# A change to a kernel

A Trainium2 kernel in Tile. Each change is traced through the code before it is run; then its result is given, and at the end why.

## The inputs

The reference program's inputs, by name, type and shape:

~~~text
x: float32 [4, 256, 256]
ctx_1024: float32 [4, 4096, 256]
L0_xattn_Wq: float32 [256, 256]
L0_xattn_bq: float32 [256]
L0_xattn_Wk: float32 [256, 256]
L0_xattn_bk: float32 [256]
L0_xattn_Wv: float32 [256, 256]
L0_xattn_bv: float32 [256]
L0_xattn_Wh: float32 [256, 256]
L0_xattn_bh: float32 [256]
L0_attn_Wqkv: float32 [256, 768]
L0_attn_bqkv: float32 [768]
L0_attn_Wout: float32 [256, 256]
L0_attn_bout: float32 [256]
L0_attn_omega: float32 [2, 16, 16, 32]
L0_attn_quad_nodes: float32 [2]
L0_attn_quad_weights: float32 [2]
L0_ffn_w_gate: int32 [768, 256]
L0_ffn_w_up: int32 [768, 256]
L0_ffn_w_down: int32 [256, 768]
~~~

## The kernel

This version passes the check below.

~~~python
import itertools
from contextlib import ExitStack
import numpy as np
import concourse.bass as bass
import concourse.tile as tile
from concourse import mybir
from concourse._compat import with_exitstack
from concourse.masks import make_identity
F32 = mybir.dt.float32
AF = mybir.ActivationFunctionType
ALU = mybir.AluOpType
AX = mybir.AxisListType
PSUM = bass.MemoryType.PSUM
ET = mybir.EngineType
P = 128
B, T, D = 4, 256, 256
S = 4096
H, HD = 16, 16
KC = D // P
NT = B * T // P
NQ = H // 4
CH = 512
NCH = S // CH
KT = CH // P
VW = H * (HD + 1) + 16
VP = 8 * (HD + 1) + 16
R, M = 2, 32
HID = 768
NH = HID // P
LN_EPS = 1e-5
@with_exitstack
def perceiver_layer(
    ctx: ExitStack, tc: tile.TileContext,
    x, ctxT, wqP, bqP, wkP, bkP, wvP, bvP, whT, bh,
    wqkv, bqkv, wout, bout, omega, nodes, weights, w_gate, w_up, w_down,
    out,
):
    nc = tc.nc
    const = ctx.enter_context(tc.tile_pool(name="const", bufs=1))
    def load(src, shape, name, dtype=F32, queue=None, pool=const):
        t = pool.tile(shape, dtype, tag=name, name=name)
        (queue or nc.scalar).dma_start(out=t, in_=src)
        return t
    xr = const.tile([P, NT, D], F32, tag="xr", name="xr")
    for t in range(NT):
        nc.scalar.dma_start(out=xr[:, t, :], in_=x[t * P : (t + 1) * P, :])
    wq_sb = load(wqP, [P, KC, NQ * P], "wq_sb")
    bq_sb = load(bqP, [P, NQ], "bq_sb")
    bk_sb = const.tile([P, KC], F32, tag="bk_sb", name="bk_sb")
    for q in range(NQ):
        for j in range(4):
            h = 4 * (q % 2) + j
            nc.gpsimd.dma_start(
                out=bk_sb[h * HD : (h + 1) * HD, q // 2 : q // 2 + 1],
                in_=bkP[32 * j + 1 : 32 * j + 1 + HD, q : q + 1],
            )
    bv_sb = load(bvP.partition_broadcast(P), [P, VW], "bv_sb")
    wh_sb = load(whT, [P, KC, D], "wh_sb")
    bh_sb = load(bh.partition_broadcast(P), [P, D], "bh_sb")
    wqkv_sb = load(wqkv, [P, KC, 3 * D], "wqkv_sb")
    bqkv_sb = load(bqkv.partition_broadcast(P), [P, 3 * D], "bqkv_sb")
    om_sb = load(omega, [P, 2, P], "om_sb")
    nod = load(nodes, [P, 1], "nod")
    wei = load(weights, [P, 1], "wei")
    wout_sb = load(wout, [P, KC, D], "wout_sb")
    bout_sb = load(bout.partition_broadcast(P), [P, D], "bout_sb")
    ident = const.tile([P, P], F32, tag="ident", name="ident")
    make_identity(nc, ident)
    eps = const.tile([P, 1], F32, tag="eps", name="eps")
    nc.gpsimd.memset(eps, LN_EPS)
    def layernorm(z, tiles, pool):
        n = len(tiles)
        mv = pool.tile([P, n, 2], F32, tag="ln_mv", name="ln_mv")
        for i, t in enumerate(tiles):
            st = pool.tile([P, 6], F32, tag="ln_st", name="ln_st")
            nc.vector.bn_stats(st, xr[:, t, :])
            nc.vector.bn_aggr(mv[:, i, :], st)
        rs = pool.tile([P, n], F32, tag="ln_rs", name="ln_rs")
        nc.scalar.activation(rs, mv[:, :, 1], AF.Sqrt, bias=eps)
        nc.vector.reciprocal(rs, rs)
        for i, t in enumerate(tiles):
            nc.vector.tensor_scalar(
                z[:, t, :], xr[:, t, :], mv[:, i, 0:1], rs[:, i : i + 1], ALU.subtract, ALU.mult
            )
    def transposed(dst, src, psum, tag):
        n = src.shape[1] // P
        ps = psum.tile([P, n, P], F32, tag=tag, name="tr")
        for k in range(n):
            nc.tensor.transpose(ps[:, k, :], src[:, k * P : (k + 1) * P], ident)
        nc.scalar.copy(dst, ps)
    cross_attention(tc, xr, ctxT, wq_sb, bq_sb, wkP, bk_sb, wvP, bv_sb, wh_sb, bh_sb,
                    ident, layernorm, transposed)
    late = ctx.enter_context(tc.tile_pool(name="late", bufs=1))
    ints = [
        load(src, shape, name, mybir.dt.int32, nc.sync, late)
        for src, shape, name in (
            (w_gate, [P, KC, HID], "wg_i"), (w_up, [P, KC, HID], "wu_i"), (w_down, [P, NH, D], "wd_i"))
    ]
    work = ctx.enter_context(tc.tile_pool(name="work", bufs=2))
    sq2s = late.tile([P, 1], F32, tag="sq2s", name="sq2s")
    nc.vector.tensor_scalar(sq2s, nod, 0.0, 2.0, ALU.max, ALU.mult)
    nc.scalar.activation(sq2s, sq2s, AF.Sqrt)
    fac = late.tile([P, 1], F32, tag="fac", name="fac")
    nc.vector.tensor_scalar(fac, wei, 0.0, 1.0 / M, ALU.max, ALU.mult)
    mask = late.tile([P, 3, P], F32, tag="mask", name="mask")
    nc.gpsimd.memset(mask, 1.0)
    for i in (0, 2):
        nc.gpsimd.affine_select(
            out=mask[:, i, :], in_=mask[:, i, :], compare_op=ALU.is_ge, fill=0.0, base=0,
            pattern=[[1, P]], channel_multiplier=-1,
        )
    z = late.tile([P, NT, D], F32, tag="z", name="z")
    zT = late.tile([P, KC, B * T], F32, tag="zT", name="zT")
    qkT = late.tile([P, 4, B * T], F32, tag="qkT", name="qkT")
    va = late.tile([P, NT, H, HD + 1], F32, tag="va", name="va")
    nc.gpsimd.memset(va[:, :, :, HD : HD + 1], 1.0)
    qk = late.tile([P, NT, 2 * D], F32, tag="qk", name="qk")
    nrm = late.tile([P, NT, 2 * H], F32, tag="nrm", name="nrm")
    att = late.tile([P, NT, D], F32, tag="att", name="att")
    with tc.tile_pool(name="ps_q", bufs=2, space=PSUM) as ps_q:
        layernorm(z, range(NT), work)
        for t in range(NT):
            ts = slice(t * P, (t + 1) * P)
            transposed(zT[:, :, ts], z[:, t, :], ps_q, "tr")
            pqk = ps_q.tile([P, 2 * D], F32, tag="pqk", name="pqk")
            pv = ps_q.tile([P, D], F32, tag="pv", name="pv")
            for ps, cols in ((pqk, slice(0, 2 * D)), (pv, slice(2 * D, 3 * D))):
                for k in range(KC):
                    nc.tensor.matmul(
                        ps, lhsT=zT[:, k, ts], rhs=wqkv_sb[:, k, cols], start=k == 0, stop=k == KC - 1
                    )
            nc.vector.tensor_tensor(qk[:, t, :], pqk, bqkv_sb[:, : 2 * D], ALU.add)
            nc.vector.tensor_tensor(
                va[:, t, :, :HD], pv.rearrange("p (h d) -> p h d", d=HD),
                bqkv_sb[:, 2 * D :].rearrange("p (h d) -> p h d", d=HD), ALU.add,
            )
            sq = work.tile([P, 2 * D], F32, tag="sq", name="sq")
            nc.gpsimd.tensor_tensor(sq, qk[:, t, :], qk[:, t, :], ALU.mult)
            nc.vector.tensor_reduce(nrm[:, t, :], sq.rearrange("p (h d) -> p h d", d=HD), AX.X, ALU.add)
        nc.scalar.activation(nrm, nrm, AF.Sqrt)
        nc.vector.tensor_scalar(nrm, nrm, 1e-12, None, ALU.max)
        nc.vector.reciprocal(nrm, nrm)
        for t in range(NT):
            qkn = work.tile([P, 2 * D], F32, tag="qkn", name="qkn")
            nc.vector.tensor_tensor(
                qkn.rearrange("p (h d) -> p h d", d=HD),
                qk[:, t, :].rearrange("p (h d) -> p h d", d=HD),
                nrm[:, t, :].unsqueeze(2).to_broadcast([P, 2 * H, HD]), ALU.mult,
            )
            transposed(qkT[:, :, t * P : (t + 1) * P], qkn, ps_q, "tr")
    with tc.tile_pool(name="ps_f", bufs=4, space=PSUM) as ps_f, \
            tc.tile_pool(name="ps_a", bufs=2, space=PSUM) as ps_a, \
            tc.tile_pool(name="ps_o", bufs=2, space=PSUM) as ps_o:
        def features(pair):
            rows = slice(32 * (pair % 4), 32 * (pair % 4) + 32)
            got = []
            for s in range(2):
                f = work.tile([P, B * T], F32, tag=f"f{s}", name=f"f{s}")
                for c in range(B * T // 512):
                    cs = slice(c * 512, (c + 1) * 512)
                    ps = ps_f.tile([P, 512], F32, tag="pf", name="pf")
                    nc.tensor.matmul(
                        ps, lhsT=om_sb[rows, pair // 4, :], rhs=qkT[rows, 2 * s + pair // 4, cs],
                        start=True, stop=True,
                    )
                    nc.vector.tensor_scalar(f[:, cs], ps, sq2s, nod, ALU.mult, ALU.subtract)
                nc.gpsimd.tensor_scalar(f, f, 20.0, -20.0, ALU.min, ALU.max)
                nc.scalar.activation(f, f, AF.Exp)
                if s == 1:
                    nc.vector.tensor_scalar(f, f, fac, None, ALU.mult)
                got.append(f)
            return got
        def attend(pair, qf, kf):
            po = ps_o.tile([P, NT, 2, HD + 1], F32, tag="po", name="po")
            for b in range(B):
                ats = []
                for j in range(2):
                    rows = slice(64 * j, 64 * j + 64)
                    t0 = b * T
                    pa = ps_a.tile([P, 3, P], F32, tag="pa", name="pa")
                    nc.tensor.matmul(
                        pa[:, 0:2, :], lhsT=kf[rows, t0 : t0 + P], rhs=qf[rows, t0 : t0 + T],
                        start=True, stop=True,
                    )
                    nc.tensor.matmul(
                        pa[:, 2, :], lhsT=kf[rows, t0 + P : t0 + T], rhs=qf[rows, t0 + P : t0 + T],
                        start=True, stop=True,
                    )
                    at = work.tile([P, 3, P], F32, tag="at", name="at", bufs=4)
                    nc.vector.tensor_tensor(at, pa, mask, ALU.mult)
                    ats.append(at)
                for j, at in enumerate(ats):
                    h = 2 * pair + j
                    nc.tensor.matmul(
                        po[:, 2 * b, j, :], lhsT=at[:, 0, :], rhs=va[:, 2 * b, h, :], start=True, stop=True
                    )
                    for i in range(2):
                        nc.tensor.matmul(
                            po[:, 2 * b + 1, j, :], lhsT=at[:, 1 + i, :], rhs=va[:, 2 * b + i, h, :],
                            start=i == 0, stop=i == 1,
                        )
            den = work.tile([P, NT, 2], F32, tag="den", name="den")
            nc.vector.tensor_scalar(den, po[:, :, :, HD], 1e-6, None, ALU.max)
            nc.vector.reciprocal(den, den)
            nc.vector.tensor_tensor(
                att[:, :, 2 * pair * HD : 2 * (pair + 1) * HD].rearrange("p t (j d) -> p t j d", d=HD),
                po[:, :, :, :HD], den.unsqueeze(3).to_broadcast([P, NT, 2, HD]), ALU.mult,
            )
        ready = features(0)
        for pair in range(H // 2):
            following = features(pair + 1) if pair + 1 < H // 2 else None
            attend(pair, *ready)
            ready = following
    wg, wu, wd = (
        late.tile(list(w.shape), F32, tag=f"w{i}", name=f"w{i}") for i, w in enumerate(ints)
    )
    for w, w_i in zip((wg, wu, wd), ints):
        nc.vector.tensor_scalar(w, w_i, 1.0 / 127.0, None, ALU.mult)
    with tc.tile_pool(name="ps_t", bufs=1, space=PSUM) as ps_t, \
            tc.tile_pool(name="ps_y", bufs=2, space=PSUM) as ps_y, \
            tc.tile_pool(name="ps_g", bufs=2, space=PSUM) as ps_g:
        for t in range(NT):
            oT = work.tile([P, KC, P], F32, tag="oT", name="oT")
            transposed(oT, att[:, t, :], ps_t, "tr")
            py = ps_y.tile([P, D], F32, tag="py", name="py")
            for k in range(KC):
                nc.tensor.matmul(py, lhsT=oT[:, k, :], rhs=wout_sb[:, k, :], start=k == 0, stop=k == KC - 1)
            y = work.tile([P, D], F32, tag="y", name="y")
            nc.vector.tensor_tensor(y, py, bout_sb, ALU.add)
            nc.gpsimd.tensor_tensor(xr[:, t, :], xr[:, t, :], y, ALU.add)
        for half in range(2):
            tiles = range(half * NT // 2, (half + 1) * NT // 2)
            layernorm(z, tiles, work)
            for t in tiles:
                transposed(zT[:, :, t * P : (t + 1) * P], z[:, t, :], ps_t, "tr")
        for half in range(2):
            tok = slice(half * 512, (half + 1) * 512)
            hT = work.tile([P, NH, 512], F32, tag="hT", name="hT")
            for n in range(NH):
                ns = slice(n * P, (n + 1) * P)
                pg = ps_g.tile([P, 512], F32, tag="pg", name="pg")
                pu = ps_g.tile([P, 512], F32, tag="pu", name="pu")
                for ps, w in ((pg, wg), (pu, wu)):
                    for k in range(KC):
                        nc.tensor.matmul(ps, lhsT=w[:, k, ns], rhs=zT[:, k, tok], start=k == 0, stop=k == KC - 1)
                sg = work.tile([P, 512], F32, tag="sg", name="sg")
                nc.scalar.activation(sg, pg, AF.Silu)
                nc.vector.tensor_tensor(hT[:, n, :], sg, pu, ALU.mult)
            for i in range(4):
                t = half * 4 + i
                pd = ps_y.tile([P, D], F32, tag="py", name="pd")
                for n in range(NH):
                    nc.tensor.matmul(
                        pd, lhsT=hT[:, n, i * P : (i + 1) * P], rhs=wd[:, n, :], start=n == 0, stop=n == NH - 1
                    )
                o = work.tile([P, D], F32, tag="o", name="o")
                nc.vector.tensor_tensor(o, pd, xr[:, t, :], ALU.add)
                nc.sync.dma_start(out=out[t * P : (t + 1) * P, :], in_=o)
def cross_attention(tc, xr, ctxT, wq_sb, bq_sb, wkP, bk_sb, wvP, bv_sb, wh_sb, bh_sb,
                    ident, layernorm, transposed):
    nc = tc.nc
    NU = B * NQ
    NR = 2 * S // (2 * P)
    LEAD = 4
    with ExitStack() as st:
        big = st.enter_context(tc.tile_pool(name="big", bufs=1))
        cpool = st.enter_context(tc.tile_pool(name="cpool", bufs=4))
        upool = st.enter_context(tc.tile_pool(name="upool", bufs=2))
        qT = big.tile([P, NQ, B * T], F32, tag="qT", name="qT")
        kts = [[big.tile([P, S], F32, tag=f"kt{i}{j}", name="kt") for j in range(2)] for i in range(2)]
        vs = [
            [big.tile([P, KT, VP], F32, tag=f"v{i}_{c}", name="v") for c in range(NCH)] for i in range(2)
        ]
        negs = [big.tile([P, 2, 4, 32], F32, tag=f"neg{i}", name="neg") for i in range(2)]
        wk_sb = big.tile([P, KC, D], F32, tag="wk_sb", name="wk_sb")
        wv_sb = big.tile([P, KC, D], F32, tag="wv_sb", name="wv_sb")
        with tc.tile_pool(name="wide", bufs=1) as wide:
            wk = wide.tile([P, KC, H, 32], F32, tag="wk", name="wk")
            nc.sync.dma_start(out=wk, in_=wkP.rearrange("p k (h r) -> p k h r", r=32))
            wv = wide.tile([P, KC, VW], F32, tag="wv", name="wv")
            nc.sync.dma_start(out=wv, in_=wvP)
            for k in range(KC):
                nc.vector.tensor_copy(
                    wk_sb[:, k, :].rearrange("p (h d) -> p h d", d=HD), wk[:, k, :, 1 : 1 + HD]
                )
                nc.vector.tensor_copy(
                    wv_sb[:, k, :].rearrange("p (h d) -> p h d", d=HD),
                    wv[:, k, : H * (HD + 1)].rearrange("p (h e) -> p h e", e=HD + 1)[:, :, :HD],
                )
        with tc.tile_pool(name="ln1", bufs=2) as ln1, tc.tile_pool(name="ps_i", bufs=2, space=PSUM) as ps_i:
            z = ln1.tile([P, NT, D], F32, tag="z1", name="z1", bufs=1)
            zT = ln1.tile([P, KC, B * T], F32, tag="zT1", name="zT1", bufs=1)
            layernorm(z, range(NT), ln1)
            for t in range(NT):
                transposed(zT[:, :, t * P : (t + 1) * P], z[:, t, :], ps_i, "tr")
            for c in range(B * T // 512):
                cs = slice(c * 512, (c + 1) * 512)
                for q in range(NQ):
                    ps = ps_i.tile([P, 512], F32, tag="pq", name="pq")
                    for k in range(KC):
                        nc.tensor.matmul(
                            ps, lhsT=wq_sb[:, k, q * P : (q + 1) * P], rhs=zT[:, k, cs],
                            start=k == 0, stop=k == KC - 1,
                        )
                    nc.vector.tensor_scalar(qT[:, q, cs], ps, bq_sb[:, q : q + 1], None, ALU.add)
        for i in range(2):
            for kt in kts[i]:
                nc.gpsimd.memset(kt, 0.0)
                for j in range(4):
                    nc.gpsimd.memset(kt[32 * j : 32 * j + 1, :], 1.0)
            for v in vs[i]:
                nc.gpsimd.memset(v, 1.0)
            nc.gpsimd.memset(negs[i], 0.0)
        small = st.enter_context(tc.tile_pool(name="small", bufs=2))
        epool = st.enter_context(tc.tile_pool(name="epool", bufs=2))
        ps_t = st.enter_context(tc.tile_pool(name="ps_t", bufs=3, space=PSUM))
        ps_m = st.enter_context(tc.tile_pool(name="ps_m", bufs=3, space=PSUM))
        ps_v = st.enter_context(tc.tile_pool(name="ps_v", bufs=1, space=PSUM))
        ps_x = st.enter_context(tc.tile_pool(name="ps_x", bufs=1, space=PSUM))
        items = [(what, p, c) for p in range(2 * B) for what in "kv" for c in range(NCH)]
        contexts = []
        loads = iter(items)
        def load_context():
            for _, p, c in itertools.islice(loads, 1):
                t = cpool.tile([P, KC, CH], F32, tag="ctx", name="ctx")
                nc.sync.dma_start(out=t, in_=ctxT[p // 2, c])
                contexts.append(t)
        def context(p, c):
            load_context()
            return contexts.pop(0)
        for _ in range(3):
            load_context()
        def key(p, c):
            m, x = p % 2, context(p, c)
            pk = ps_x.tile([P, CH], F32, tag="x", name="pk")
            for k in range(KC):
                nc.tensor.matmul(
                    pk, lhsT=wk_sb[:, k, m * P : (m + 1) * P], rhs=x[:, k, :],
                    start=k == 0, stop=k == KC - 1,
                )
            ku = upool.tile([P, CH], F32, tag="ku", name="ku")
            nc.scalar.activation(ku, pk, AF.Identity, bias=bk_sb[:, m : m + 1])
            for h in range(8):
                r0 = 32 * (h % 4) + 1
                nc.sync.dma_start(
                    out=kts[p % 2][h // 4][r0 : r0 + HD, c * CH : (c + 1) * CH],
                    in_=ku[h * HD : (h + 1) * HD, :],
                )
        def value(p, c):
            m, x = p % 2, context(p, c)
            pv = ps_x.tile([P, KT, P], F32, tag="x", name="pv")
            for i in range(KT):
                for k in range(KC):
                    nc.tensor.matmul(
                        pv[:, i, :], lhsT=x[:, k, i * P : (i + 1) * P], rhs=wv_sb[:, k, m * P : (m + 1) * P],
                        start=k == 0, stop=k == KC - 1,
                    )
            nc.scalar.copy(
                vs[p % 2][c][:, :, : 8 * (HD + 1)].rearrange("p t (h d) -> p t h d", d=HD + 1)[:, :, :, :HD],
                pv.rearrange("p t (h d) -> p t h d", d=HD),
            )
        mxs, qas, pavs, es, rows_of = {}, {}, {}, {}, {}
        def maxima(s):
            u, w = divmod(s, NR)
            b, q = divmod(u, NQ)
            c, i = divmod(w // 2, 2)
            if w == 0:
                mxs[u] = small.tile([P, 2, 4, NCH], F32, tag="mx", name="mx")
            kt, mx = kts[u // 2 % 2][u % 2], mxs[u]
            t0 = b * T + i * P
            heads = (2, 3) if w % 2 == 0 else (0, 1)
            pms = [ps_m.tile([P, CH], F32, tag="pm", name="pm") for _ in heads]
            def products():
                for j, pm in zip(heads, pms):
                    rows = slice(32 * j, 32 * j + 32)
                    nc.tensor.matmul(
                        pm, lhsT=qT[rows, q, t0 : t0 + P], rhs=kt[rows, c * CH : (c + 1) * CH],
                        start=True, stop=True,
                    )
            def reduce():
                for j, pm in zip(heads, pms):
                    nc.vector.tensor_reduce(mx[:, i, j, c : c + 1], pm, AX.X, ALU.max)
            return products, reduce
        def shift(u):
            b, q = divmod(u, NQ)
            neg = negs[u % 2]
            nc.vector.tensor_reduce(neg[:, :, :, 0], mxs.pop(u), AX.X, ALU.max, negate=True)
            def turn():
                pn = ps_x.tile([P, T], F32, tag="x", name="pn")
                for i in range(2):
                    nc.tensor.transpose(
                        pn[:, i * P : (i + 1) * P], neg[:, i].rearrange("p j r -> p (j r)"), ident
                    )
                qas[u] = small.tile([P, T], F32, tag="qa", name="qa")
                nc.vector.tensor_tensor(qas[u], pn, qT[:, q, b * T : (b + 1) * T], ALU.add)
            return turn
        def scores(r):
            u, w = divmod(r, NR)
            n, g = divmod(w, 2)
            kt, qa = kts[u // 2 % 2][u % 2], qas[u]
            pts = [ps_t.tile([P, 2, T], F32, tag="pt", name="pt") for _ in range(2)]
            def products(i):
                for j, pt in enumerate(pts):
                    rows = slice(32 * (2 * g + j), 32 * (2 * g + j) + 32)
                    ks = slice((2 * n + i) * P, (2 * n + i + 1) * P)
                    nc.tensor.matmul(pt[:, i, :], lhsT=kt[rows, ks], rhs=qa[rows, :], start=True, stop=True)
            def exps():
                for j, pt in enumerate(pts):
                    e = epool.tile([P, 2, T], F32, tag=f"e{2 * g + j}", name=f"e{2 * g + j}")
                    nc.scalar.activation(e, pt, AF.Exp, scale=0.25)
                    es[r // 2, 2 * g + j] = e
            return products, exps
        def product(n, i):
            u, w = divmod(n, NR // 2)
            q = u % NQ
            if w == 0 and i == 0:
                pavs[u] = ps_v.tile([P, T], F32, tag="pav", name="pav")
            t = 2 * w + i
            v = vs[u // 2 % 2][t // KT]
            for h in range(4):
                c0 = (4 * (q % 2) + h) * (HD + 1)
                nc.tensor.matmul(
                    pavs[u][32 * h : 32 * h + 32, :], lhsT=v[:, t % KT, c0 : c0 + 32],
                    rhs=es[n, h][:, i, :], start=t == 0, stop=t == S // P - 1,
                )
            if i == 1:
                for h in range(4):
                    del es[n, h]
        def finish(u):
            b, q = divmod(u, NQ)
            av = small.tile([P, T], F32, tag="av", name="av")
            def copy():
                nc.vector.tensor_copy(av, pavs.pop(u))
            def normalise():
                if q % 2 == 0:
                    rows_of[b] = small.tile([P, D], F32, tag="xo", name="xo")
                xo = rows_of[b]
                pt = ps_x.tile([P, 2, 4, 32], F32, tag="x", name="pt_x")
                for i in range(2):
                    nc.tensor.transpose(
                        pt[:, i].rearrange("p j r -> p (j r)"), av[:, i * P : (i + 1) * P], ident
                    )
                rd = small.tile([P, 2, 4], F32, tag="rd", name="rd")
                nc.vector.reciprocal(rd, pt[:, :, :, HD])
                on = small.tile([P, 2, 4, HD], F32, tag="on", name="on")
                nc.vector.tensor_tensor(
                    on, pt[:, :, :, :HD], rd.unsqueeze(3).to_broadcast([P, 2, 4, HD]), ALU.mult
                )
                bias = bv_sb[:, 4 * q * (HD + 1) : 4 * (q + 1) * (HD + 1)].rearrange("p (h e) -> p h e", e=HD + 1)
                for i in range(2):
                    nc.gpsimd.tensor_tensor(on[:, i], on[:, i], bias[:, :, :HD], ALU.add)
                for i in range(2):
                    for j in range(4):
                        r0 = 64 * (q % 2) + 16 * j + 8 * i
                        nc.sync.dma_start(
                            out=xo[r0 : r0 + 8, :].rearrange("a (r d) -> a r d", d=HD),
                            in_=on[:, i, j, :],
                        )
            def turn():
                oT = small.tile([P, KC, P], F32, tag="oT1", name="oT1")
                px = ps_x.tile([P, KC, P], F32, tag="x", name="px")
                for k in range(KC):
                    nc.tensor.transpose(px[:, k, :], rows_of[b][:, k * P : (k + 1) * P], ident)
                nc.vector.tensor_copy(oT, px)
                rows_of[b] = oT
            def project():
                t, oT = 2 * b + q // 2, rows_of.pop(b)
                py = ps_x.tile([P, D], F32, tag="x", name="py1")
                for k in range(KC):
                    nc.tensor.matmul(
                        py, lhsT=oT[:, k, :], rhs=wh_sb[:, k, :], start=k == 0, stop=k == KC - 1
                    )
                y = small.tile([P, D], F32, tag="y1", name="y1")
                nc.vector.tensor_tensor(y, py, bh_sb, ALU.add)
                nc.gpsimd.tensor_tensor(xr[:, t, :], xr[:, t, :], y, ALU.add)
            return [copy, normalise] + ([turn, project] if q % 2 == 1 else [])
        with tc.manual_schedule(engines={ET.PE, ET.Activation, ET.DVE, ET.SP}):
            for c in range(NCH):
                key(0, c)
            for s in range(NR + LEAD):
                products, reduce = maxima(s)
                products()
                reduce()
                if s % 4 == 1 and s < NR:
                    value(0, s // 4)
                if s == NR - 1:
                    turn = shift(0)
            turn()
            after = {}
            for r in range(NU * NR + 2):
                u, w = divmod(r, NR)
                if r < NU * NR:
                    products, exps = scores(r)
                    s = r + NR + LEAD
                    more = maxima(s) if s < NU * NR else None
                    products(0)
                    if more:
                        more[0]()
                    products(1)
                    exps()
                    if more:
                        more[1]()
                if r >= 2:
                    product(r // 2 - 1, r % 2)
                if w == 1 and u > 0:
                    pieces = finish(u - 1)
                    pieces[0]()
                    for at, piece in zip((5, 17, 21), pieces[1:]):
                        after[r + at] = piece
                if r >= NU * NR:
                    continue
                if w == NR - LEAD - 1 and u + 1 < NU:
                    after[r + 2] = shift(u + 1)
                if w % 4 == 3:
                    p = u // 2 + 1
                    if p < 2 * B:
                        (key if u % 2 == 0 else value)(p, w // 4)
                if r in after:
                    after.pop(r)()
            for r in sorted(after):
                after.pop(r)()
def _heads_apart(w, ones):
    out = np.zeros((H, 32) + w.shape[1:], w.dtype)
    out[:, 1 : 1 + HD] = w.reshape((H, HD) + w.shape[1:])
    if ones:
        out[:, 0] = 1
    return out.reshape((H * 32,) + w.shape[1:])
def _rows(w):
    return w.reshape(-1, P, w.shape[-1]).transpose(1, 0, 2)
def _laid_out(x, ctx_1024, p):
    f32 = np.float32
    wv = np.zeros((VW, D), f32)
    bv = np.zeros((VW,), f32)
    wv[: H * (HD + 1)].reshape(H, HD + 1, D)[:, :HD] = p["xattn_Wv"].reshape(H, HD, D)
    bv[: H * (HD + 1)].reshape(H, HD + 1)[:, :HD] = p["xattn_bv"].reshape(H, HD)
    bv[: H * (HD + 1)].reshape(H, HD + 1)[:, HD] = 1
    om = np.zeros((2, 4, 2, HD, 2, R, M), f32)
    by_head = p["attn_omega"].transpose(1, 2, 0, 3).reshape(2, 4, 2, HD, R, M)
    for j in range(2):
        om[:, :, j, :, j] = by_head[:, :, j]
    per_feature = lambda v: np.tile(np.repeat(v, M), 2).reshape(P, 1)
    return {
        "x": x.reshape(B * T, D),
        "ctxT": ctx_1024.reshape(B, NCH, CH, KC, P).transpose(0, 1, 4, 3, 2),
        "wqP": _rows(_heads_apart(p["xattn_Wq"], False).T),
        "bqP": _heads_apart(p["xattn_bq"], False).reshape(NQ, P).T,
        "wkP": _rows(_heads_apart(p["xattn_Wk"], False).T),
        "bkP": _heads_apart(p["xattn_bk"], True).reshape(NQ, P).T,
        "wvP": _rows(wv.T),
        "bvP": bv,
        "whT": _rows(p["xattn_Wh"].T),
        "bh": p["xattn_bh"],
        "wqkv": _rows(p["attn_Wqkv"]),
        "bqkv": p["attn_bqkv"],
        "wout": _rows(p["attn_Wout"]),
        "bout": p["attn_bout"],
        "omega": om.reshape(2, P, P).transpose(1, 0, 2),
        "nodes": per_feature(p["attn_quad_nodes"]),
        "weights": per_feature(p["attn_quad_weights"]),
        "w_gate": _rows(p["ffn_w_gate"].T),
        "w_up": _rows(p["ffn_w_up"].T),
        "w_down": _rows(p["ffn_w_down"].T),
    }
def kernel(**inputs):
    import concourse.bacc as _bacc
    from concourse.bass_utils import run_bass_kernel_spmd as _run
    params = {k[3:]: np.asarray(v) for k, v in inputs.items() if k.startswith("L0_")}
    laid_out = _laid_out(np.asarray(inputs["x"]), np.asarray(inputs["ctx_1024"]), params)
    nc = _bacc.Bacc("TRN2", target_bir_lowering=False, num_devices=1)
    arrays, args = {}, []
    for name, a in laid_out.items():
        a = np.ascontiguousarray(a)
        arrays[f"in_{name}_dram"] = a
        args.append(
            nc.dram_tensor(f"in_{name}_dram", a.shape, mybir.dt.from_np(a.dtype), kind="ExternalInput").ap()
        )
    out = nc.dram_tensor("out_0_dram", (B * T, D), F32, kind="ExternalOutput").ap()
    with tile.TileContext(nc) as tc:
        perceiver_layer(tc, *args, out)
    r = _run(nc, [arrays], core_ids=[0])
    return r.results[0]["out_0_dram"].reshape(B, T, D)
~~~

## The check

Each version is built for the chip and then run in the instruction-level simulator with its race detector on. The run must end, and the outputs must be finite and agree with the reference within bounds. A version can fail by a data race, a semaphore race, a deadlock, NaN or inf, wrong values, a read of memory that it has not written, or a refusal by the build. The simulator fills memory that was never written with NaN and refuses most reads of bytes that still belong to an earlier tile. Tile gives a tile its slot at its first write; tiles of one tag take their slots in the order in which the code first writes them, while other ready work may be reordered; a deadlock over slots is found when the kernel is built.

## Change 1, to the kernel above

~~~diff
--- before.py
+++ after.py
@@ -333,32 +333,42 @@
         def key(p, c):
             m, x = p % 2, context(p, c)
             pk = ps_x.tile([P, CH], F32, tag="x", name="pk")
-            for k in range(KC):
+            def half(k):
                 nc.tensor.matmul(
                     pk, lhsT=wk_sb[:, k, m * P : (m + 1) * P], rhs=x[:, k, :],
                     start=k == 0, stop=k == KC - 1,
                 )
-            ku = upool.tile([P, CH], F32, tag="ku", name="ku")
-            nc.scalar.activation(ku, pk, AF.Identity, bias=bk_sb[:, m : m + 1])
-            for h in range(8):
-                r0 = 32 * (h % 4) + 1
-                nc.sync.dma_start(
-                    out=kts[p % 2][h // 4][r0 : r0 + HD, c * CH : (c + 1) * CH],
-                    in_=ku[h * HD : (h + 1) * HD, :],
-                )
+            def out():
+                ku = upool.tile([P, CH], F32, tag="ku", name="ku")
+                nc.scalar.activation(ku, pk, AF.Identity, bias=bk_sb[:, m : m + 1])
+                for h in range(8):
+                    r0 = 32 * (h % 4) + 1
+                    nc.sync.dma_start(
+                        out=kts[p % 2][h // 4][r0 : r0 + HD, c * CH : (c + 1) * CH],
+                        in_=ku[h * HD : (h + 1) * HD, :],
+                    )
+            return half, out
         def value(p, c):
             m, x = p % 2, context(p, c)
             pv = ps_x.tile([P, KT, P], F32, tag="x", name="pv")
-            for i in range(KT):
-                for k in range(KC):
-                    nc.tensor.matmul(
-                        pv[:, i, :], lhsT=x[:, k, i * P : (i + 1) * P], rhs=wv_sb[:, k, m * P : (m + 1) * P],
-                        start=k == 0, stop=k == KC - 1,
-                    )
-            nc.scalar.copy(
-                vs[p % 2][c][:, :, : 8 * (HD + 1)].rearrange("p t (h d) -> p t h d", d=HD + 1)[:, :, :, :HD],
-                pv.rearrange("p t (h d) -> p t h d", d=HD),
-            )
+            def half(part):
+                for i in range(2 * part, 2 * part + 2):
+                    for k in range(KC):
+                        nc.tensor.matmul(
+                            pv[:, i, :], lhsT=x[:, k, i * P : (i + 1) * P],
+                            rhs=wv_sb[:, k, m * P : (m + 1) * P], start=k == 0, stop=k == KC - 1,
+                        )
+            def out():
+                nc.scalar.copy(
+                    vs[p % 2][c][:, :, : 8 * (HD + 1)].rearrange("p t (h d) -> p t h d", d=HD + 1)[:, :, :, :HD],
+                    pv.rearrange("p t (h d) -> p t h d", d=HD),
+                )
+            return half, out
+        def whole(item):
+            half, out = item
+            half(0)
+            half(1)
+            out()
         mxs, qas, pavs, es, rows_of = {}, {}, {}, {}, {}
         def maxima(s):
             u, w = divmod(s, NR)
@@ -476,13 +486,13 @@
             return [copy, normalise] + ([turn, project] if q % 2 == 1 else [])
         with tc.manual_schedule(engines={ET.PE, ET.Activation, ET.DVE, ET.SP}):
             for c in range(NCH):
-                key(0, c)
+                whole(key(0, c))
             for s in range(NR + LEAD):
                 products, reduce = maxima(s)
                 products()
                 reduce()
                 if s % 4 == 1 and s < NR:
-                    value(0, s // 4)
+                    whole(value(0, s // 4))
                 if s == NR - 1:
                     turn = shift(0)
             turn()
@@ -500,21 +510,27 @@
                     exps()
                     if more:
                         more[1]()
-                if r >= 2:
-                    product(r // 2 - 1, r % 2)
-                if w == 1 and u > 0:
-                    pieces = finish(u - 1)
-                    pieces[0]()
-                    for at, piece in zip((5, 17, 21), pieces[1:]):
-                        after[r + at] = piece
-                if r >= NU * NR:
-                    continue
-                if w == NR - LEAD - 1 and u + 1 < NU:
-                    after[r + 2] = shift(u + 1)
-                if w % 4 == 3:
-                    p = u // 2 + 1
-                    if p < 2 * B:
-                        (key if u % 2 == 0 else value)(p, w // 4)
+                if r % 2 == 1:
+                    if r >= 3:
+                        product(r // 2 - 1, 0)
+                        product(r // 2 - 1, 1)
+                    if w == 1 and u > 0:
+                        pieces = finish(u - 1)
+                        pieces[0]()
+                        for at, piece in zip((6, 18, 22), pieces[1:]):
+                            after[r + at] = piece
+                    if w == NR - LEAD - 1 and u + 1 < NU:
+                        turn = shift(u + 1)
+                elif r < NU * NR:
+                    if w == NR - LEAD and u + 1 < NU:
+                        turn()
+                    if u // 2 + 1 == 2 * B:
+                        continue
+                    if w % 4 == 0:
+                        item = (key if u % 2 == 0 else value)(u // 2 + 1, w // 4)
+                    item[0](w % 4 // 2)
+                    if w % 4 == 2:
+                        item[1]()
                 if r in after:
                     after.pop(r)()
             for r in sorted(after):
~~~

### Trace

1. Diff, in order.
   - `key`: the two matmuls into `pk` (pool `ps_x`, tag `x`, one slot) become `half(k)`. The `ku` activation and eight SP DMAs into `kts` become `out()`.
   - `value`: the eight matmuls into `pv` (same slot) become `half(part)`, and the copy into `vs` becomes `out()`.
   - `whole`: new, runs both halves and then `out`.
   - Prologue: `key` and `value` are wrapped in `whole`.
   - Main loop: both `product` calls move to odd `r`. The `finish` offsets become 6, 18, 22. The turn of `shift` moves from w=29 to w=28. Items start at w%4==0 and end at w%4==2. The skip of `r >= NU*NR` is rewritten.

2. Constants. `NR = 2*4096//256 = 32`, `NU = 16`, `NU*NR = 512`, and `r` runs over 0..513. NR is even, so the parity of `r` equals the parity of `w`.

3. Do the halves cover the same work? `KC = 2`, so key halves 0 and 1 give k=0 with start and k=1 with stop. `KT = 4`, so `range(2*part, 2*part+2)` gives i=0,1 and then 2,3, each with both k. `m`, `x`, `pk` and `pv` are locals of one call, so a later call cannot rebind them. `whole` reproduces the old sequence. Item index: `w % 4 // 2` is 0 at w%4==0 and 1 at w%4==2. Work is identical.

4. Does another tile of tag `x` come between the halves? That is the sharpest question, since `ps_x` has one slot and PE order is fixed. An item holds it from w=4c to `item[1]()` at w=4c+2. Other users:
   - Pieces from w=1: 1+6=7, 1+18=19, 1+22=23, all w%4==3.
   - `turn()` of `shift` at w=28, placed above `item = ...`. The previous item ended at w=26, and `pn` is written and read by `tensor_tensor` before the new `pk` is first written.
   
   So the sequence is 6 out, 7 `pt_x`, 8 new item; 18, 19 `px`, 20; 22, 23 `py1`, 24; 26, 28 `pn`, 28 item, 30 out. No overlap, no slot cycle. The readers of each (DVE or ScalarE) are emitted before the next writer on PE.

5. Is the open `pk` accumulation disturbed? Between half 0 and half 1, PE writes `pt`, `pm` and `pav`, tiles of other pools and so other banks. The Trainium skill's PSUM page says `first_mm` clears bits only in the bank holding the output. Nothing with tag `x` intervenes (step 4), so the k=1 matmul adds to k=0. For `pv`, group i=0's k=0 and k=1 are adjacent, and a later start clears bits but not the finished data.

6. `product` on odd r. At r=3, `r//2-1 = 0`, so product(0,0) and (0,1). At r=5, n=1. At r=513, n=255, whose (255,1) has t=31 and stop. All n from 0 to 255 occur once. Its inputs `es[n, 0..1]` come from r=2n and `es[n, 2..3]` from r=2n+1, both before r=2n+3. At r=1 the guard `r >= 3` skips.

7. Slots of `epool`, 2 per tag. e0 is written at r=2n (n), 2n+2 (n+1), 2n+4 (n+2). The last read of n is at r=2n+3, before 2n+4. e2 is written at 2n+1, 2n+3, 2n+5; the read at 2n+3 follows, and slot reuse is at 2n+5. On PE the products that feed the exp at 2n+4 come after product(n,1), so the exp's slot wait points backwards. No cycle.

8. `pavs`, one slot. `pavs[u]` is first written at r=32u+3 (n=16u, w=0, i=0). The last product of unit u-1, n=16u-1, runs at r=32u+1, followed in the same branch by `finish(u-1)` and `pieces[0]()`, the copy. So the copy reads a complete sum and precedes reuse. At r=513, u=16, w=1 gives `finish(15)`.

9. Are any pieces lost? Keys in `after` are all odd: r odd plus 6, 18, 22. The `continue` for `u // 2 + 1 == 2 * B` (u=14,15) is only on even r, so it skips no key. Keys 519, 531, 535 are drained by `for r in sorted(after)`. For u=14, `turn()` at w=28 stands above that `continue`, so `qas[15]` exists. At r=512 neither branch runs and nothing was due.

10. `shift`. At w=27, `maxima` had s = 32u+27+36 = 32(u+1)+31, the last slice of unit u+1, and `more[1]()` is emitted before `shift(u + 1)`. `turn` is then called at w=28 of the same u; the inner `turn` of `finish` is a different local. `mx` for u+2 is first written at w=28, with 2 slots and `mx[u]` long released. `qas[u+1]` reuses the slot of `qas[u-1]`, last read at unit u-1's w=31. Ready by w=0 of the next unit.

11. `kts` reuse, starting earlier than before. For u even, `key(p, 0)` with p=u/2+1 writes `kts[p%2]` by DMA at w=2. Its old readers are scores of units u-2 and u-1, finished in program order at r=32u-1, and maxima of those units are earlier still. During w<28 maxima read unit u+1, the other buffer. At w=28 maxima begin unit u+2, chunk 0, written by the DMA of w=2; chunk 7 is emitted at w=30 and first read at w'=28, i.e. unit u+1 w=24. Tile puts semaphores between the DMA and PE, so queue order is not relied on.

12. `vs` reuse. For u odd, `value(p, c)` writes `vs[p%2]` at w=4c+2. Old readers are products of units u-3 and u-2, the last at r=32(u-1)+1. New readers start at unit u+1, w=3, after chunk 7 at w=30. Every chunk precedes its reader.

13. Context slots. A call loads item n+3 and pops n, using four slots n..n+3. The load needs item n-1's last matmul, its half 1, emitted two iterations earlier. The SP wait refers to earlier PE work. p reaches 7 at u=12,13; beyond that no item is built, so `contexts.pop(0)` never meets an empty list.

14. Queue cycles. On ScalarE, `ku` or the `vs` copy follows half 1 on PE in the same iteration and is followed by the exps of r+1, so the `pt` slot of r+1 depends only on exps of r. On DVE the copy of `pav` at w=1 waits for products already emitted, and the next `pm` slot wait is behind it on both sides. On SP, the `xo` DMAs at w=7 wait for GpSimd adds that depend on DVE work emitted first. `ku` has two slots and its DMAs are issued in order. Every wait points backwards.

15. Space and operands: no new tile, shape, dtype or engine operand appears, so on these the build meets nothing new.

16. Weighing. No fault came out of the steps. The riskiest new access is the second half into `pk` or `pv` two iterations later in a single-slot bank; it is closed by `zip((6, 18, 22), pieces[1:])` landing on w%4==3 and by `turn()` standing ahead of the item at w=28. The forecast is that the version passes.

Verdict before the run: it passes the check (chance of passing: 94 in 100).

### Result

The version passed the check. It also gave the right result on a Trainium2 chip.

## Why change 1 passed

A near version deadlocked:

~~~text
DeadlockException: Deadlock detected!
Tile pn_1479 (needed by I-1480, InstMatmult from kernel.py::401) is waiting for a slot of tag 'x' of pool 'ps_x' (bufs=1); all of that tag's slots are held by pk_1453.
If the tiles on a line above must be live at the same time, raise bufs= for their tag or give some of them another tag.
  line 590, in kernel: with tile.TileContext(nc) as tc:
~~~

From that version to this one:

~~~diff
--- before.py
+++ after.py
@@ -521,6 +521,10 @@
                             after[r + at] = piece
                     if w == NR - LEAD - 1 and u + 1 < NU:
-                        after[r + 2] = shift(u + 1)
-                elif r < NU * NR and u // 2 + 1 < 2 * B:
+                        turn = shift(u + 1)
+                elif r < NU * NR:
+                    if w == NR - LEAD and u + 1 < NU:
+                        turn()
+                    if u // 2 + 1 == 2 * B:
+                        continue
                     if w % 4 == 0:
                         item = (key if u % 2 == 0 else value)(u // 2 + 1, w // 4)
~~~

The easiest place to break is the one slot of tag `x` in `ps_x`. An item now holds it from `item[0](0)` at w % 4 == 0 until `out` reads it at w % 4 == 2, and PE is under `tc.manual_schedule`, so its order is the printed one. Any other `x` tile first written at w % 4 == 1, or at w % 4 == 2 before the second half, waits for a slot whose release lies behind it on PE.

The near version did this with `after[r + 2] = shift(u + 1)`. Set at w = 27, it ran the turn at w = 29, between the halves of the item begun at w = 28. The message says exactly so: `pn_1479`, needed by a matmul instruction, waits for tag `x`, held by `pk_1453`.

Here `turn = shift(u + 1)` stays at w = 27 and `turn()` runs at w = 28, above `item = ...`. The item before ended at w = 26, so `pn` is written and read before the new `pk` or `pv`. The pieces of `finish` that take an `x` tile fall at w = 7, 19 and 23, each, where items run, after an `out` and before the next item. The rule comes from the code (one slot, fixed PE order) and the message.

The trace in hindsight. The forecast was right, and step 4 decided it: it listed every user of tag `x` and placed `pn` ahead of the item at w = 28. One statement in step 14 is false: "the `pt` slot of r+1 depends only on exps of r". `ps_t` has three slots and each iteration takes two, so the first `pt` of r+1 reuses the second of r-1, and only the second waits for an exp of r. Both exps are emitted earlier, so its conclusion stands. The counts in steps 6 to 13 hold on recount. The clean build settles the doubt about slot cycles, and the run in the simulator settles the values. The chip run separately gave the right result.

To carry over. When work that holds a single-slot PSUM tag is split across iterations of a manually ordered loop, list every other first write to that tag with its iteration number, and check that none falls between the first part and the read that frees the slot.
